# A change to a kernel

A Trainium2 kernel in raw Bass for eight cores. Each change is traced through the code before it is run; then its result is given, and at the end why.

## The inputs

From the reference program:

~~~python
kernel_name = 'mk_adaln_d1_jaxref_1024_0f520a'
def setup_inputs(seed: int = 0):
    np.random.seed(seed)
    _w = jnp.asarray
    def _L0_attn_setup():
        import math
        import jax, jax.numpy as jnp
        import numpy as np
        NUM_BUCKETS = 32
        MAX_DISTANCE = 128
        HEADS = 16
        D_MODEL = 1024
        SEQ = 1024
        BATCH = 4
        SCALE = (D_MODEL // HEADS) ** (-0.5)
        def _rel_pos_bucket_causal(seq_len):
            pos = jnp.arange(seq_len)
            n = jnp.maximum(pos[:, None] - pos[None, :], 0)
            max_exact = NUM_BUCKETS // 2
            val_large = max_exact + (jnp.log(jnp.maximum(n, 1).astype(jnp.float32) / max_exact) / math.log(MAX_DISTANCE / max_exact) * (NUM_BUCKETS - max_exact)).astype(jnp.int32)
            val_large = jnp.minimum(val_large, NUM_BUCKETS - 1)
            return jnp.where(n < max_exact, n, val_large)
        key = jax.random.key(seed)
        ks = jax.random.split(key, 6)
        s = 0.02
        return {'x': jax.random.normal(ks[0], (BATCH, SEQ, D_MODEL), jnp.float32), 'Wq': jax.random.normal(ks[1], (D_MODEL, D_MODEL), jnp.float32) * s, 'bq': jnp.zeros((D_MODEL,), jnp.float32), 'Wk': jax.random.normal(ks[2], (D_MODEL, D_MODEL), jnp.float32) * s, 'bk': jnp.zeros((D_MODEL,), jnp.float32), 'Wv': jax.random.normal(ks[3], (D_MODEL, D_MODEL), jnp.float32) * s, 'bv': jnp.zeros((D_MODEL,), jnp.float32), 'Wo': jax.random.normal(ks[4], (D_MODEL, D_MODEL), jnp.float32) * s, 'bo': jnp.zeros((D_MODEL,), jnp.float32), 'rel_emb': jax.random.normal(ks[5], (NUM_BUCKETS, HEADS), jnp.float32) * s}
    _L0_attn_in = _L0_attn_setup()
    def _L0_ffn_setup():
        import jax, jax.numpy as jnp
        import numpy as np
        IN_F = 1024
        OUT_F = 1024
        B, S = (8, 4096)
        def _pack_ternary(tern):
            enc = (tern + 1.0).astype(jnp.int32).reshape(-1)
            return (enc[0::4] | enc[1::4] << 2 | enc[2::4] << 4 | enc[3::4] << 6).astype(jnp.int32)
        key = jax.random.key(seed)
        kx, kw = jax.random.split(key)
        x = jax.random.normal(kx, (B, S, IN_F), dtype=jnp.float32)
        w = jax.random.normal(kw, (OUT_F, IN_F), dtype=jnp.float32) * 0.02
        scale = jnp.maximum(jnp.mean(jnp.abs(w)), 1e-05)
        wn = w / scale
        tern = jnp.sign(wn) * (jnp.abs(wn) > 0.5).astype(jnp.float32)
        packed = _pack_ternary(tern)
        bias = jnp.zeros((OUT_F,), dtype=jnp.float32)
        return {'x': x, 'packed_weight': packed, 'weight_scale': scale.reshape(1), 'bias': bias}
    _L0_ffn_in = _L0_ffn_setup()
    _L0_c = _w((lambda *s: np.random.randn(*s).astype(np.float32) * 0.05)(8, 1024))
    _L0_wmod = _w((lambda *s: np.random.randn(*s).astype(np.float32) * 0.05)(1024, 6 * 1024) * (1024 ** -0.5))
    _d = {
        "L0_attn_x": _L0_attn_in["x"],
        "L0_attn_Wq": _L0_attn_in["Wq"],
        "L0_attn_bq": _L0_attn_in["bq"],
        "L0_attn_Wk": _L0_attn_in["Wk"],
        "L0_attn_bk": _L0_attn_in["bk"],
        "L0_attn_Wv": _L0_attn_in["Wv"],
        "L0_attn_bv": _L0_attn_in["bv"],
        "L0_attn_Wo": _L0_attn_in["Wo"],
        "L0_attn_bo": _L0_attn_in["bo"],
        "L0_attn_rel_emb": _L0_attn_in["rel_emb"],
        "L0_ffn_packed_weight": _L0_ffn_in["packed_weight"],
        "L0_ffn_weight_scale": _L0_ffn_in["weight_scale"],
        "L0_ffn_bias": _L0_ffn_in["bias"],
        "L0_c": _L0_c,
        "L0_wmod": _L0_wmod,
    }
    _x0 = _d["L0_attn_x"]
    _d["L0_attn_x"] = jax.random.normal(jax.random.fold_in(jax.random.key(seed), 1), (8, 2048, 1024), dtype=_x0.dtype)
    del _x0
    return _d
~~~

## The kernel

This version passes the check below. Parts that the changes do not touch are left out, as marked.

~~~python
import math
from contextlib import ExitStack
import ml_dtypes
import numpy as np
import concourse.bass as bass
import concourse.mybir as mybir
from concourse.ap import AP
from concourse.bass_utils import run_bass_kernel_spmd
F32 = mybir.dt.float32
F32R = mybir.dt.float32r
BF16 = mybir.dt.bfloat16
F16 = mybir.dt.float16
# ... lines 13 to 16 left out
SEQ = 2048
D = 1024
NH = 16
NT = SEQ // 128
NCH = D // 128
NP = NH // 2
NQC = SEQ // 512
# ... lines 24 to 28 left out
MULTIPLY = (12, 14, 18, 24)
STEPS = [(qc, d, kt) for qc in range(NQC) for d in range(NP) for kt in range(4 * qc + 4)]
STEP_NO = {s: i for i, s in enumerate(STEPS)}
NEAR = [s for s in STEPS if s[2] - 4 * s[0] >= -1]
NEAR_NO = {s: i for i, s in enumerate(NEAR)}
PSUM_KINDS = ("T1", "K", "Q", "V", "O", "T2", "F", "MG", "WB", "SD")
def _blk(qc, d, which):
    return BLOCK_NO[which, max(qc, 1), d]
# ... lines 37 to 50 stand in the diff
            ("O", t + 3, 0), ("OE", t + 2, 0), ("OE", t + 2, 1), ("Z2", t + 1), ("QZ", t), ("O", t + 3, 1),
            ("H2", t + 1), ("T2", t), ("Z2", t + 2), ("QZ", t + 1), ("B", t), ("OE", t + 3, 0), ("OE", t + 3, 1),
            ("F", t, 0), ("F", t, 1), ("H2", t + 2), ("T2", t + 1), ("Z2", t + 3), ("B", t + 1), ("QZ", t + 2),
            ("F", t + 1, 0), ("F", t + 1, 1), ("H2", t + 3), ("T2", t + 2), ("B", t + 2), ("QZ", t + 3),
            ("F", t + 2, 0), ("F", t + 2, 1), ("B", t + 3), ("T2", t + 3), ("F", t + 3, 0), ("F", t + 3, 1)]
def _project(pr):
    more = [t for t in (2 * pr + 2, 2 * pr + 3) if t < NT]
# ... lines 58 to 115 stand in the diff
def _make_order():
    order = []
    blocks, loads = [], []
    def put_out(item):
        order.append(("out", item))
        if item[0] == "O" and item[2] == 1:
            order.append(("R2", item[1]))
        if item[0] == "F" and item[2] == 1:
            order.append(("ST", item[1]))
            if item[1] + 3 < NT - 1:
# ... lines 126 to 169 stand in the diff
            if item[0] == "Z1":
# ... lines 171 to 188 stand in the diff
    loads.clear()
    end = len(STEPS) - 1
    order += [("SU", end), ("NM", end)]
    for item in AFTER:
        order.append(item)
        if item[0] == "OE":
            put_out(("O", *item[1:]))
        elif item[0] == "RB":
            order.append(("NX", end))
        elif item[0] in PSUM_KINDS and item[0] != "O":
            put_out(item)
    return order
# ... lines 201 to 215 stand in the diff
HT_BY_A = [i[1] for i in ORDER if i[0] == "out" and i[1][0] == "T1" and i[1] not in HT_BY_V]
MG_READ = [2, 4, 6, 8, 9, 10, 11, 12]
PAIRS_BEFORE = {s: sum(1 for c, d, kt in STEPS[:s] if kt == 4 * c + 3) for s in range(len(STEPS))}
# ... lines 219 to 230 left out
def build_nc():
# ... lines 232 to 241 left out
    bqc_d = dt("bqc", [128, 8], F32, kind="ExternalInput")
    bkc_d = dt("bkc", [128, 8], F32, kind="ExternalInput")
# ... lines 244 to 256 left out
    def place(name, shape, dtp, offset):
        return nc.alloc_sbuf_tensor_at(name, shape, dtp, offset=offset)
    def sb(name, shape, dtp):
        size = {F32: 4, F32R: 4, I32: 4, BF16: 2, F16: 2}[dtp] * int(np.prod(shape[1:]))
        at = state["at"]
        state["at"] = at + -(-size // 32) * 32
        return place(name, shape, dtp, at), at
    with ExitStack() as ctx:
        sK, at_k = sb("sK", [128, NQC, NP, 512], BF16)
        sV, at_v = sb("sV", [128, NT, NH, 65], BF16)
        sQ0, at_q0 = sb("sQ0", [128, NP, 512], BF16)
        sQ1, _ = sb("sQ1", [128, NP, 512], BF16)
        sQ = [sQ0, sQ1]
        hT0, _ = sb("hT0", [128, NCH, 512], BF16)
        sz, _ = sb("sz", [128, 2, D], BF16)
        wv, _ = sb("wv_s", [128, 2, NCH, 512], BF16)
        wo, at_wo = sb("wo_s", [128, NCH, D], BF16)
# ... lines 274 to 280 stand in the diff
        q16, at_q = sb("q16", [128, D], F16)
# ... lines 282 to 290 stand in the diff
        srb, _ = sb("srb", [128, 2, 512], BF16)
        eye, _ = sb("eye_s", [128, 128], BF16)
        eyeh, _ = sb("eyeh_s", [128, 128], F16)
        sbqc, _ = sb("sbqc", [128, 8], F32)
        sbkc, _ = sb("sbkc", [128, 8], F32)
        sbvc, _ = sb("sbvc", [128, 8], F32)
        sccol, _ = sb("sccol", [128, 8], F32)
        ssil, _ = sb("ssil", [128, 8], F32)
        csil2, _ = sb("csil2", [128, 8, 2], F32R)
        a1c, _ = sb("a1c", [128, 16], F32)
        swsc, _ = sb("swsc", [128, 1], F32)
        pwr, _ = sb("pwr", [128, 1], F32)
        bv16, _ = sb("bv16", [128, 8], BF16)
        ones, _ = sb("ones", [1, 128], BF16)
        one2, _ = sb("one2", [1, 2], F32R)
        st6, _ = sb("st6", [128, 2, 2, 6], F32)
        st2, _ = sb("st2", [128, 2, 2], F32)
        rstd, _ = sb("rstd", [128, 2], F32)
        snm, _ = sb("snm", [128, 2], F32)
        st6b, _ = sb("st6b", [128, 2, 2, 6], F32)
        st2b, _ = sb("st2b", [128, 2, 2], F32)
        rstdb, _ = sb("rstdb", [128, 2], F32)
        snmb, _ = sb("snmb", [128, 2], F32)
        sam, _ = sb("sam", [128, 2], F32)
        srm, _ = sb("srm", [128, 2], F32)
        srs, _ = sb("srs", [128, 2], F32)
        skap, _ = sb("skap", [128, 4], F32)
# ... lines 318 to 323 left out
        ssr = place("ssr", [1, 2, 512], F32R, at_wqk)
# ... lines 325 to 345 left out
        p_o = ps("p_o", [128, 1024])
        p_f = [ps(f"p_f{i}", [128, 512]) for i in range(2)]
        def out_of(item, dtp=F32):
            b = BANK[item]
            n = 512 if dtp == F32 else 1024
            if b < 2:
                return p_f[b].bitcast(dtp)[:] if dtp != F32 else p_f[b][:]
            t = p_s[(b - 2) // 2]
            t = t.bitcast(dtp) if dtp != F32 else t
            return t[:, n * (b % 2):n * (b % 2) + n]
# ... lines 356 to 361 left out
        l_ccol, l_bqc, l_bkc, l_bvc, l_wsc = (sem(n) for n in ("l_ccol", "l_bqc", "l_bkc", "l_bvc", "l_wsc"))
# ... lines 363 to 365 left out
        l_wv0, l_wv1, l_bo, l_fb, l_pk, l_out = (sem(n) for n in ("l_wv0", "l_wv1", "l_bo", "l_fb", "l_pk", "l_out"))
# ... lines 367 to 370 left out
        l_wqk = [sem(f"l_wqk{i}") for i in range(12)]
        l_den, l_rec = sem("l_den"), sem("l_rec")
        l_rb = [sem(f"l_rb{i}") for i in range(2)]
        l_wst = [sem(f"l_wst{i}") for i in range(2)]
        t_tau, t_m1, t_ht, t_k, t_q, t_v = (sem(n) for n in ("t_tau", "t_m1", "t_ht", "t_k", "t_q", "t_v"))
        t_wb, t_s, t_pv, t_o, t_t2, t_f = (sem(n) for n in ("t_wb", "t_s", "t_pv", "t_o", "t_t2", "t_f"))
        t_mk, t_sd, t_rb = sem("t_mk"), sem("t_sd"), sem("t_rb")
        v_set, a_sil, a_tau, v_m1, v_ht, v_k, v_q, a_v = (
            sem(n) for n in ("v_set", "a_sil", "a_tau", "v_m1", "v_ht", "v_k", "v_q", "a_v"))
        v_bn1, v_st1, g_r1, a_z1, a_ht = (sem(n) for n in ("v_bn1", "v_st1", "g_r1", "a_z1", "a_ht"))
        a_p, v_p, a_sum, v_num, v_rec, v_nrm = (sem(n) for n in ("a_p", "v_p", "a_sum", "v_num", "v_rec", "v_nrm"))
        v_mg, v_gat, v_wo, v_un, v_wf, v_bo, v_ca, v_cb, v_one = (
# ... lines 383 to 388 left out
        def out_wait(e, g):
            if g[0] == "T1" and g in HT_BY_V:
                e.wait_ge(v_ht, 4 * (HT_BY_V.index(g) + 1))
            elif g[0] == "T1":
                e.wait_ge(a_ht, 4 * (HT_BY_A.index(g) + 1))
            elif g[0] == "K":
                e.wait_ge(v_k, NTH[g])
            elif g[0] == "Q":
                e.wait_ge(v_q, NTH[g])
            elif g[0] == "V":
                e.wait_ge(a_v, NTH[g])
            elif g[0] == "MG":
                e.wait_ge(v_mg, MG_READ[g[1]])
            elif g[0] == "WB":
                e.wait_ge(v_ca, NTH[g])
            elif g[0] == "SD":
                e.wait_ge(v_rec, 2 * NP * NQC - 1)
            elif g[0] == "O":
                e.wait_ge(v_o, NTH[g])
            elif g[0] == "T2" and g[1] < 12:
                e.wait_ge(v_qt, NTH[g])
            elif g[0] == "T2":
                e.wait_ge(a_qt, NTH[g] - 12)
            elif g[0] == "F":
                e.wait_ge(v_y, NTH[g])
        def columns_wait(e, pr):
            e.wait_ge(v_ht, 4 * sum(1 for g in HT_BY_V if g[1] <= pr))
            e.wait_ge(a_ht, 4 * sum(1 for g in HT_BY_A if g[1] <= pr))
# ... lines 417 to 426 left out
        def tensor(e):
            def bank(item, dtp=F32):
                if BANK[item] >= 2 and item[0] in ("O", "SD", "T2", "F"):
                    e.wait_ge(a_p, len(STEPS))
                if PREV[item] is not None:
                    out_wait(e, PREV[item])
                return out_of(item, dtp)
            e.wait_ge(l_rel, 16)
            e.wait_ge(l_oh, 16)
            e.matmul(p_o[0:16, 0:128], srel[:], soh[:], start=True, stop=True).then_inc(t_tau, 1)
            def first_columns(j):
                if j == 0:
                    e.wait_ge(v_set, 5)
                elif j == 4:
                    e.wait_ge(v_set, 6)
# ... lines 442 to 448 left out
            def transposes(pr, g):
                pb = bank(("T1", pr, g), BF16)
                e.wait_ge(a_z1, 2 * pr + 2)
                if pr == 0:
                    e.wait_ge(l_eye, 16)
                for ci in range(4):
                    for i in range(2):
# ... lines 456 to 484 stand in the diff
                        c = 2 * k + i
# ... lines 486 to 499 stand in the diff
                if kt == 0:
                    e.wait_ge(v_q, NTH[("Q", qc, d)])
                if kt % 4 == 0:
                    e.wait_ge(v_k, NTH[("K", kt // 4, d)])
                if s >= 2:
                    e.wait_ge(a_p, s - 1)
                else:
                    for g in GROUPS:
                        if BANK[g] >= 2 and ORDER.index(g) < FIRST_QK:
                            out_wait(e, g)
# ... lines 510 to 515 left out
            def weighted(s):
                qc, d, kt = STEPS[s]
                qoff = max(0, 128 * kt - 512 * qc)
                if STEPS[s] in NEAR_NO:
                    e.wait_ge(v_p, NEAR_NO[STEPS[s]] + 1)
                else:
                    e.wait_ge(a_p, s + 1)
                e.wait_ge(a_v, NTH[("V", kt, d // 4)])
                if s == 0:
                    e.wait_ge(v_set, 1)
                if STEPS[s] == (3, 0, 12):
                    e.wait_ge(v_one, 1)
                if kt == 0 and s:
# ... lines 529 to 549 stand in the diff
                    e.wait_ge(v_nrm, NP * NQC + 1)
                e.matmul(out_of(("O", t, half)), sQ[1][:, NCH - 1, 128 * (t % 4):128 * (t % 4 + 1)],
                         wo[:, NCH - 1, 512 * half:512 * (half + 1)], start=False, stop=True).then_inc(t_o, 1)
            def sums_by_rows():
                pb = bank(("SD",))
                e.wait_ge(a_sum, NP * NQC)
                e.wait_ge(v_set, 13)
# ... lines 557 to 560 left out
            def inverses_for_all():
                e.wait_ge(v_rec, 2 * NP * NQC)
                e.wait_ge(v_num, 2 * NP * NQC)
# ... lines 564 to 567 left out
            def transposed_integers(t):
                pb = bank(("T2", t), F16)
                e.wait_ge(a_q, t + 1)
                if t == 0:
                    e.wait_ge(l_eyeh, 16)
# ... lines 573 to 608 stand in the diff
                    sums_by_rows()
                elif item[0] == "RB":
# ... lines 611 to 618 stand in the diff
            e.memset(stau[:, 0:127], -1e30).then_inc(v_set, 1)
            e.memset(stau[:, 240:384], 0.0).then_inc(v_set, 1)
            e.wait_ge(a_sil, 1)
            e.tensor_copy(csil2[:], ssil[:].unsqueeze(2).to_broadcast([128, 8, 2])).then_inc(v_set, 1)
            e.wait_ge(t_tau, 1)
            e.tensor_copy(st5[:], p_o[0:16, 0:128]).then_inc(v_set, 1)
            e.wait_ge(v_set, 6)
            e.tensor_scalar(st5[:], st5[:], st5[:, 127:128], None, ALU.subtract).then_inc(v_set, 1)
            e.wait_ge(v_set, 7)
            e.tensor_copy(stau[:, 127:240], st5[:, 0:113]).then_inc(v_set, 1)
            e.wait_ge(a_tau, 1)
            e.tensor_copy(staub[:], stau[:]).then_inc(v_set, 1)
            e.tensor_copy(csilb[:], ssil[:].unsqueeze(2).to_broadcast([128, 8, 128])).then_inc(v_set, 1)
            e.memset(ones[:], 1.0).then_inc(v_set, 1)
            e.memset(sinv[0:1, 0:2], 1.0).then_inc(v_set, 1)
            e.wait_ge(v_set, 12)
            e.tensor_copy(one2[:], sinv[0:1, 0:2]).then_inc(v_set, 1)
# ... lines 636 to 650 left out
            def out_transposes(pr, g):
                qc = pr // 2
                pb = out_of(("T1", pr, g), BF16)
# ... lines 654 to 670 left out
                e.tensor_scalar(sK[:, qc, d, :], out_of(("K", qc, d)),
                                sbkc[:, d:d + 1], None, ALU.add).then_inc(v_k, 1)
# ... lines 673 to 678 left out
                e.tensor_scalar(sQ[qc % 2][:, d, :], out_of(("Q", qc, d)),
                                sbqc[:, d:d + 1], None, ALU.add).then_inc(v_q, 1)
            def out_rows(g):
                row, half = g // 2, g % 2
                pb = out_of(("MG", g))
# ... lines 684 to 739 left out
            def out_bias_row(half):
                e.wait_ge(t_wb, half + 1)
                e.wait_ge(v_bo, 1)
                e.tensor_add(cAr[:, 512 * half:512 * (half + 1)], out_of(("WB", half))[0:1, :],
                             brow[:, 512 * half:512 * (half + 1)]).then_inc(v_ca, 1)
            def last_ones():
                e.wait_ge(v_cb, 1)
                e.wait_ge(v_wf, 8)
                e.memset(sV[:, 12:16, :, 64:65], 1.0).then_inc(v_one, 1)
            def near(s):
                if STEPS[s] not in NEAR_NO:
                    return
                qc, d, kt = STEPS[s]
                if qc == 0 and kt == 0 and d in (0, 2):
                    e.wait_ge(l_E[d // 2], 16)
# ... lines 755 to 761 stand in the diff
                e.wait_ge(t_pv, s + 1)
                for hb in (0, 1):
                    o = 64 * hb
                    e.tensor_copy(sQ[qc % 2][o:o + 64, d, :], p_o[0:64, 512 * hb:512 * (hb + 1)]).then_inc(v_num, 1)
            def invert(s):
                n = PAIRS_BEFORE[s]
                e.wait_ge(l_den, 16 * (n + 1))
                e.reciprocal(sinv[:], sden[:]).then_inc(v_rec, 1)
# ... lines 770 to 773 left out
            def invert_last():
                n = NP * NQC - 1
                e.wait_ge(t_sd, 1)
                e.reciprocal(sinv[:], out_of(("SD",))[:, 0:16].rearrange("p (i o) -> p i o", o=2)[:, :, 0]).then_inc(v_rec, 1)
# ... lines 778 to 799 left out
                e.tensor_add(x, x, out_of(("O", t, half))).then_inc(v_o, 1)
# ... lines 801 to 838 left out
                e.tensor_scalar(qT[:, t % 2, :], out_of(("T2", t), F16),
                                float(ROUND), None, ALU.subtract).then_inc(v_qt, 1)
# ... lines 841 to 845 left out
                e.scalar_tensor_tensor(xr(t)[:, cols], out_of(("F", t, half)), skap[:, t % 4:t % 4 + 1], xr(t)[:, cols],
                                       ALU.mult, ALU.add).then_inc(v_y, 1)
# ... lines 848 to 895 left out
        def scalar(e):
            e.wait_ge(l_ccol, 16)
            e.activation(ssil[:], sccol[:], AF.Silu, bias=F0, scale=F1).then_inc(a_sil, 1)
            e.wait_ge(v_set, 8)
            e.activation(stau[:], stau[:], AF.Exp, bias=F0, scale=F1).then_inc(a_tau, 1)
            def exponentials(s):
# ... lines 902 to 910 stand in the diff
                n = PAIRS_BEFORE[s]
                e.wait_ge(t_pv, s + 1)
                if n == NP * NQC - 1:
                    e.wait_ge(t_k, NP * NQC)
# ... lines 915 to 921 stand in the diff
                if t >= 2:
                    e.wait_ge(t_ht, NTH[("T1", t // 2 - 1, 1)])
                e.activation(sz[:, t % 2, :], x1(t), AF.Identity, scale=rstd[:, t % 2:t % 2 + 1],
                             bias=snm[:, t % 2:t % 2 + 1]).then_inc(a_z1, 1)
            def out_transposes(pr):
                qc = pr // 2
                pb = out_of(("T1", pr, 1), BF16)
                e.wait_ge(t_ht, NTH[("T1", pr, 1)])
# ... lines 930 to 948 left out
            def out_values(t, half):
# ... lines 950 to 952 left out
                pb = out_of(("V", t, half)).rearrange("p (h c) -> p h c", c=64)
# ... lines 954 to 977 left out
        def gpsimd(e):
# ... lines 979 to 982 left out
            def load_block(n):
                which, _, d = BLOCKS[n]
# ... lines 985 to 995 left out
            def norm(t, stats, scale, shift, done, ready, free):
# ... lines 997 to 1006 left out
                e.tensor_scalar(shift[:, b], stats[:, t % 2, 0:1], scale[:, b], -1.0,
                                ALU.mult, ALU.mult).then_inc(done, 1)
            def next_block(which, qc, d):
                n = _blk(qc, d, which)
                after = [m for m in range(n + 1, len(BLOCKS)) if BLOCK_AT[m] == BLOCK_AT[n]][:1]
                for m in after:
                    e.wait_ge((t_k, t_q)[which], NTH[("KQ"[which], qc, d)])
# ... lines 1014 to 1022 left out
            for item in ORDER:
                if item[0] == "L1":
                    norm(item[1], st2, rstd, snm, g_r1, v_st1, a_z1)
                elif item[0] == "LD":
                    next_block("KQ".index(item[1]), *item[2:])
                elif item[0] == "LM":
                    for n in range(4):
# ... lines 1030 to 1042 stand in the diff
                e.dma_start(out=xr(t), in_=x_in[128 * t:128 * (t + 1), :]).then_inc(l_x2[t % 3 if t < NT - 1 else 3], 16)
            for t in range(4):
                load_x(t)
            e.dma_start(out=eye[:], in_=eye_d[:]).then_inc(l_eye, 16)
            e.wait_ge(v_set, 9)
# ... lines 1048 to 1050 left out
                    [heads.stop - heads.start, 128, 384])).then_inc(l_tau[i], 16)
            def load_table(i, heads):
                e.wait_ge(l_tau[i], 16)
# ... lines 1054 to 1061 stand in the diff
            load_table(0, slice(0, 4))
            load_x(6)
            load_x(7)
# ... lines 1065 to 1068 left out
            e.dma_start(out=swsc[:], in_=AP(wsc_d, 0, [[0, 128], [1, 1]])).then_inc(l_wsc, 16)
            def sums_to_columns(s):
                n = PAIRS_BEFORE[s]
# ... lines 1072 to 1078 stand in the diff
                if n >= 2:
                    e.wait_ge(l_rb[n % 2], 16 * (n // 2))
                e.dma_start(out=drec[n % 2].rearrange("h (p j) -> (h p) j", j=8), in_=srec[:]).then_inc(l_rec, 16)
            def inverses_to_all(s):
                n = PAIRS_BEFORE[s]
                e.wait_ge(l_rec, 16 * (n + 1))
                if n >= 2:
                    e.wait_ge(v_nrm, n - 1)
                e.dma_start(out=srb[:, n % 2, :],
                            in_=AP(drec, 1024 * (n % 2), [[512, 2], [0, 64], [1, 512]])).then_inc(l_rb[n % 2], 16)
            for item in ORDER:
# ... lines 1090 to 1093 left out
                elif item[0] == "Z1" and 6 <= item[1] < NT - 2:
                    t = item[1] + 2
                    e.wait_ge(a_z1, t - 1 if t >= 10 else t - 7)
# ... lines 1097 to 1108 stand in the diff
                elif item[0] == "WOF" and item[1] + 2 < NCH:
                    c = item[1] + 2
                    e.wait_ge(v_wo, c - 1)
                    e.dma_start(out=wst[:, c % 2, :], in_=wo_d[128 * c:128 * (c + 1), :]).then_inc(l_wst[c % 2], 16)
                elif item[0] == "X2":
# ... lines 1114 to 1116 left out
                    elif t == 2:
                        e.wait_ge(v_ca, 2)
                    elif t < NT - 1:
                        e.wait_ge(l_out, 16 * (t - 2))
                    else:
                        e.wait_ge(a_z1, NT - 1)
# ... lines 1123 to 1127 left out
            e.wait_ge(l_out, 16 * NT)
# ... lines 1129 to 1140 left out
def kernel(L0_attn_x, L0_attn_Wq, L0_attn_bq, L0_attn_Wk, L0_attn_bk,
# ... lines 1142 to 1149 left out
    blocks = [f32(w).T.reshape(8, 128, 8, 128).transpose(2, 1, 0, 3) for w in (L0_attn_Wk, L0_attn_Wq)]
# ... lines 1151 to 1156 left out
    late = wm[:, :, [2, 5, 4, 3]].reshape(4, 2, 128, 4, 2, 512)
# ... lines 1158 to 1174 left out
~~~

## The check

Each version is built for the chip and then run in the instruction-level simulator with its race detector on. The run must end, and the outputs must be finite and agree with the reference within bounds. A version can fail by a data race, a semaphore race, a deadlock, NaN or inf, wrong values, a read of memory that it has not written, or a refusal by the build. The simulator fills memory that was never written with NaN and refuses most reads of bytes that still belong to an earlier tile.

## Change 1, to the kernel above

~~~diff
--- before.py
+++ after.py
@@ -37,14 +37,13 @@
 def _feed_forward(qc, between):
     t = 4 * qc
     b = [list(x) for x in between]
-    return [("O", t, 0), ("O", t, 1), *b[0],
-            ("O", t + 1, 0), ("Z2", t), ("O", t + 1, 1), *b[1], ("H2", t),
-            ("O", t + 2, 0), ("Z2", t + 1), ("QZ", t), ("O", t + 2, 1), *b[2], ("H2", t + 1), ("B", t),
-            ("T2", t), ("Z2", t + 2), ("F", t, 0), ("QZ", t + 1), ("F", t, 1), ("H2", t + 2), ("B", t + 1), *b[3],
-            ("T2", t + 1), ("F", t + 1, 0), ("QZ", t + 2), ("F", t + 1, 1), ("B", t + 2), *b[4],
-            ("O", t + 3, 0), ("O", t + 3, 1), *b[5],
-            ("T2", t + 2), ("Z2", t + 3), ("F", t + 2, 0), ("F", t + 2, 1), ("H2", t + 3),
-            *b[6], ("QZ", t + 3), ("B", t + 3), *b[7], ("T2", t + 3), ("F", t + 3, 0), ("F", t + 3, 1)]
+    return [("O", t, 0), ("O", t, 1), *b[0], ("O", t + 1, 0), ("Z2", t), ("O", t + 1, 1), ("H2", t),
+            ("O", t + 2, 0), ("Z2", t + 1), ("QZ", t), ("O", t + 2, 1), ("H2", t + 1), ("B", t), *b[1],
+            ("T2", t), ("QZ", t + 1), ("Z2", t + 2), *b[2], ("H2", t + 2), ("B", t + 1),
+            ("T2", t + 1), ("F", t, 0), ("F", t, 1), ("QZ", t + 2), ("T2", t + 2), ("B", t + 2),
+            ("F", t + 1, 0), ("F", t + 1, 1), *b[3], ("O", t + 3, 0), ("O", t + 3, 1),
+            ("F", t + 2, 0), ("Z2", t + 3), ("F", t + 2, 1), ("H2", t + 3), *b[4], ("QZ", t + 3), *b[5],
+            ("T2", t + 3), ("B", t + 3), *b[6], ("F", t + 3, 0), ("F", t + 3, 1)]
 def _last_feed_forward(t):
     return [("O", t, 0), ("O", t, 1), ("SD",), ("O", t + 1, 0), ("RB",), ("O", t + 1, 1), ("O", t + 2, 0),
             ("OE", t, 0), ("OE", t, 1), ("O", t + 2, 1), ("OE", t + 1, 0), ("OE", t + 1, 1), ("Z2", t), ("H2", t),
@@ -58,58 +57,59 @@
     return [("T1", pr, 0), ("T1", pr, 1)] + [("L1", t) for t in more] + [("Z1", t) for t in more]
 def _values(t):
     return [("V", t, 0), ("V", t, 1)]
-COST = {"T1": 0.7, "K": 1.74, "Q": 1.74, "V": 1.74, "O": 1.74, "F": 1.74, "T2": 0.7, "MG": 2.0, "WB": 1.74}
-def _spread(seq, slots, first_weight):
-    hold = MULTIPLY[STEPS[slots[0]][0]]
+COST = {"T1": 0.6, "T2": 0.6}
+PARTS = 4
+def _parts(seq):
+    out = []
+    for item in seq:
+        if item[0] in COST:
+            out.append((item, COST[item[0]]))
+        elif item[0] in PSUM_KINDS:
+            out += [(("part", item, i), 0.435) for i in range(PARTS)]
+        else:
+            out.append((item, 0.0))
+    return out
+def _spread(seq, qc, first_weight):
+    slots = [s for s, step in enumerate(STEPS) if step[0] == qc and s % 2 == 0]
     weight = [first_weight if STEPS[s][2] == 0 else 1.0 for s in slots]
-    total = sum(COST.get(i[0], 0.0) for i in seq)
+    todo = _parts(seq)
+    total = sum(cost for _, cost in todo)
     out = {s: [] for s in slots}
-    todo = list(seq)
     done, upto = 0.0, 0.0
-    for i, (s, wt) in enumerate(zip(slots, weight)):
+    for s, wt in zip(slots, weight):
         upto += wt * total / sum(weight)
-        while todo and not (todo[0][0] == "O" and i <= hold) and done < upto - 0.5 * COST.get(todo[0][0], 0.0):
-            done += COST.get(todo[0][0], 0.0)
-            out[s].append(todo.pop(0))
-    out[slots[-1]] += todo
+        while todo and done < upto - 0.5 * todo[0][1]:
+            item, cost = todo[0]
+            if item[0] == "part" and item[1][0] == "O" and s - slots[0] <= MULTIPLY[qc]:
+                break
+            done += cost
+            out[s].append(todo.pop(0)[0])
+    out[slots[-1]] += [item for item, _ in todo]
     return out
 def _make_plan():
     before = [("L1", 0), ("L1", 1), ("Z1", 0), ("Z1", 1), ("M1", 0), ("M1", 1), ("M1", 2), ("M1", 3)] + _project(0)
     before += [("M1", 4), ("M1", 5), ("T1", 1, 0), ("T1", 1, 1), ("M1", 6), ("M1", 7)]
-    before += [("K", 0, 0), ("Q", 0, 0), ("L1", 4), ("L1", 5)] + [("V", t, 0) for t in range(4)]
-    before += [("Z1", 4), ("Z1", 5)]
-    slots = [[s for s, step in enumerate(STEPS) if step[0] == qc] for qc in range(NQC)]
-    w0 = [
-        [[("K", 0, 1), ("Q", 0, 1)], _project(2) + [("V", 0, 1)], [("V", 1, 1), ("V", 2, 1)], _project(3)],
-        [[("V", 3, 1), ("K", 0, 2)], [("Q", 0, 2), ("K", 1, 0)], [("Q", 1, 0), ("K", 1, 1)], [("Q", 1, 1)]],
-    ]
-    late = [("V", t, half) for t in range(4, 8) for half in (0, 1)]
-    for d in range(2, NP):
-        if d + 1 < NP:
-            w0.append([[("K", 1, d), ("K", 0, d + 1)], [("Q", 0, d + 1), ("Q", 1, d)], [late.pop(0)],
-                       [("MG", d - 2)] if d < 6 else [late.pop(0)]])
-        else:
-            w0.append([[("K", 1, d), late.pop(0)], [("Q", 1, d)], [], [("MG", d - 3)]])
-    w0[NP - 1][1] += late
-    fill = {slots[0][4 * d + i]: w0[d][i] for d in range(NP) for i in range(4)}
-    k2 = [("K", 2, d) for d in range(NP)]
-    q2 = [("Q", 2, d) for d in range(NP)]
+    before += [("K", 0, 0), ("Q", 0, 0)] + [("V", t, 0) for t in range(4)]
+    k0, q0, k1, q1, k2, q2, k3, q3 = ([(which, qc, d) for d in range(NP)] for qc in range(NQC) for which in "KQ")
+    v = [("V", t, half) for t in range(NT) for half in (0, 1)]
+    mg = [("MG", g) for g in range(8)]
+    seq = [k0[1], q0[1], ("L1", 4), ("L1", 5), ("Z1", 4), ("Z1", 5), k0[2], q0[2], v[1]] + _project(2)
+    seq += [k0[3], q0[3], v[3]] + _project(3) + [v[5], k0[4], q0[4], mg[0], v[7], k1[0], q1[0], k0[5], q0[5]]
+    seq += [k1[1], q1[1], mg[1], k1[2], q1[2], k0[6], q0[6], v[8], v[9], k1[3], q1[3], mg[2], k0[7], q0[7], v[10]]
+    seq += [k1[4], q1[4], v[11], mg[3], v[12], k1[5], q1[5], v[13], k1[6], q1[6], v[14], mg[4], k1[7], q1[7], v[15]]
+    fill = _spread(seq, 0, 1.0)
     wof = [("WOF", c) for c in range(NCH)]
-    seq = _project(4) + [("PK", 4)] + _values(8) + [("PK", 5), ("MG", 5), wof[0]] + _values(9) + [wof[1], ("PK", 6)]
-    seq += _project(5) + [wof[2], ("PK", 7), ("V", 10, 0), ("MG", 6), wof[3], ("V", 10, 1), ("BO",),
-                          ("V", 11, 0), wof[4], ("V", 11, 1), ("MG", 7), wof[5], k2[0], k2[1], wof[6], k2[2], wof[7]]
-    seq += [k2[3], ("WB", 0), ("PK", 0), ("WB", 1), ("PK", 1), ("FB",), ("X2", 0), ("X2", 1), ("X2", 2), k2[4],
-            ("PK", 2), k2[5], ("PK", 3), k2[6], ("ON",)]
-    seq += _feed_forward(0, [[k2[7]], [], [], [], [], q2[0:2], q2[2:4], q2[4:5]]) + q2[5:]
-    fill |= _spread(seq, slots[1], 2.5)
-    k3 = [("K", 3, d) for d in range(NP)]
-    q3 = [("Q", 3, d) for d in range(NP)]
-    seq = _project(6) + _values(12) + _project(7) + _values(13) + _values(14) + _values(15) + k3[:3]
-    seq += _feed_forward(1, [[], k3[3:4], [], [], k3[4:5], q3[0:1], q3[1:2], []]) + q3[2:4]
-    fill |= _spread(seq, slots[2], 3.0)
-    seq = q3[4:5] + k3[5:6] + q3[5:6] + k3[6:7]
-    seq += _feed_forward(2, [q3[6:7], [], k3[7:8], q3[7:8], [], [], [], []])
-    fill |= _spread(seq, slots[3], 5.0)
+    seq = _project(4) + [("PK", 4), v[16], v[17], ("PK", 5), mg[5], wof[0], v[18], wof[1], v[19], ("PK", 6)]
+    seq += _project(5) + [wof[2], ("PK", 7), v[20], mg[6], wof[3], v[21], ("BO",), wof[4], v[22], wof[5], v[23],
+                          mg[7], wof[6], k2[0], wof[7], k2[1], ("PK", 0), k2[2], ("PK", 1)]
+    seq += [("WB", 0), ("PK", 2), ("WB", 1), ("FB",), ("X2", 0), ("X2", 1), ("X2", 2), k2[3], ("PK", 3), ("ON",)]
+    seq += _feed_forward(0, [[k2[4]], [k2[5]], [k2[6]], [k2[7]], q2[0:2], q2[2:4], q2[4:5]]) + q2[5:]
+    fill |= _spread(seq, 1, 1.5)
+    seq = _project(6) + v[24:26] + _project(7) + v[26:32] + k3[:1]
+    seq += _feed_forward(1, [[], [k3[1]], [k3[2]], [k3[3]], [q3[0]], [q3[1]], [q3[2]]])
+    fill |= _spread(seq, 2, 2.0)
+    seq = [q3[3], k3[4], q3[4], k3[5], q3[5]] + _feed_forward(2, [[], [k3[6]], [q3[6]], [k3[7]], [q3[7]], [], []])
+    fill |= _spread(seq, 3, 2.0)
     after = _last_feed_forward(12)
     return before, fill, after
 BEFORE, FILL, AFTER = _make_plan()
@@ -126,44 +126,34 @@
                 loads.append(("X2", item[1] + 3))
             if item[1] == 9:
                 loads.append(("X2", NT - 1))
-    held = []
     for item in BEFORE:
         order.append(item)
-        if item[0] == "T1":
-            held.append(item)
-        elif item[0] == "M1" and item[1] % 4 == 3:
+        if item[0] == "M1" and item[1] % 4 == 3:
             order.append(("out", item))
-        elif item[0] in PSUM_KINDS:
+        elif item[0] in PSUM_KINDS and item[0] != "T1":
             put_out(item)
         if item == ("M1", 5):
             order.append(("LM",))
+        if item == ("T1", 1, 1):
+            put_out(("T1", 0, 0))
+            put_out(("T1", 1, 0))
         if item == ("M1", 7):
-            for t1 in sorted(held, key=lambda i: i[2]):
-                put_out(t1)
+            put_out(("T1", 0, 1))
+            put_out(("T1", 1, 1))
     late = []
     later = {}
     order += [("QK", 0), ("QK", 1)]
-    for s, (qc, d, kt) in enumerate(STEPS):
-        by_two = qc < NQC - 1
-        if not by_two and s + 2 < len(STEPS):
-            order.append(("QK", s + 2))
-        if s % 2 == 0 or not by_two:
-            order += [("EX", s), ("EM", s)]
+    for s in range(0, len(STEPS), 2):
+        qc, _, kt = STEPS[s]
+        order += [("EX", s), ("EM", s)]
         if kt == 0 and s:
             order += [("SU", s - 1), ("NM", s - 1)]
             later.setdefault(s + INVERT[qc], []).append(("NR", s - 1))
             later.setdefault(s + INVERT[qc] + 2, []).append(("NB", s - 1))
             later.setdefault(s + MULTIPLY[qc], []).append(("NX", s - 1))
-        if s % 2 == 0 and by_two:
-            order += [("EX", s + 1), ("EM", s + 1)]
-        for item in late:
-            if item[0] == "Z1":
-                order.append(item)
-            else:
-                put_out(item)
-        late = []
-        order += later.pop(s, [])
-        order += blocks + loads
+        order += [("EX", s + 1), ("EM", s + 1)]
+        order += late + later.pop(s, []) + later.pop(s + 1, []) + blocks + loads
+        late.clear()
         blocks.clear()
         loads.clear()
         for item in FILL[s]:
@@ -171,18 +161,13 @@
                 late.append(item)
                 continue
             order.append(item)
-            if item[0] in "KQ" and item[1] > 0:
-                blocks.append(("LD", *item))
-            if item[0] == "V" or item[0] == "T1" and item[2] == 1:
-                late.append(item)
+            if item[0] == "part" and item[2] == PARTS - 1:
+                put_out(item[1])
+                if item[1][0] in "KQ" and item[1][1] > 0:
+                    blocks.append(("LD", *item[1]))
             elif item[0] in PSUM_KINDS:
                 put_out(item)
-        if not by_two:
-            order.append(("PV", s))
-        elif s % 2:
-            order += [("QK", s + 1), ("QK", s + 2), ("PV", s - 1), ("PV", s)]
-    for item in late:
-        put_out(item)
+        order += [("QK", i) for i in (s + 2, s + 3) if i < len(STEPS)] + [("PV", s), ("PV", s + 1)]
     for s in sorted(later):
         order += later[s]
     order += blocks + loads
@@ -201,15 +186,16 @@
 ORDER = _make_order()
 FIRST_QK = ORDER.index(("QK", 0))
 LAST_PV = ORDER.index(("PV", len(STEPS) - 1))
-GROUPS = [i for i in ORDER if i[0] in PSUM_KINDS]
-BLOCK_NO = {("KQ".index(i[0]), *i[1:]): n for n, i in enumerate([i for i in ORDER if i[0] in "KQ" and i[1] > 0])}
+BEGIN = {i[1] if i[0] == "part" else i: n for n, i in enumerate(ORDER)
+         if i[0] in PSUM_KINDS or i[0] == "part" and i[2] == 0}
+GROUPS = list(BEGIN)
+BLOCK_NO = {("KQ".index(i[0]), *i[1:]): n for n, i in enumerate([g for g in GROUPS if g[0] in "KQ" and g[1] > 0])}
 BLOCKS = list(BLOCK_NO)
 BLOCK_AT = [n if n < 12 else n % 4 for n in range(len(BLOCKS))]
 BLOCK_USE = [BLOCK_AT[:n + 1].count(BLOCK_AT[n]) for n in range(len(BLOCKS))]
 BANK = {}
-for _i, _g in enumerate(ORDER):
-    if _g[0] in PSUM_KINDS:
-        BANK[_g] = len(BANK) % 6 if _i < FIRST_QK else len(BANK) % 2 if _i < LAST_PV else (len(BANK) - 1) % 6
+for _g, _i in BEGIN.items():
+    BANK[_g] = len(BANK) % 6 if _i < FIRST_QK else len(BANK) % 2 if _i < LAST_PV else (len(BANK) - 1) % 6
 PREV = {g: next((h for h in reversed(GROUPS[:n]) if BANK[h] == BANK[g]), None) for n, g in enumerate(GROUPS)}
 NTH = {g: sum(1 for h in GROUPS[:n + 1] if h[0] == g[0]) for n, g in enumerate(GROUPS)}
 HT_BY_V = [i[1] for i in ORDER if i[0] == "out" and i[1][0] == "T1" and (i[1][2] == 0 or i[1][1] == 1)]
@@ -274,7 +260,7 @@
         wf, at_wf = sb("wf_s", [128, NCH, D], BF16)
         wqk, at_wqk = sb("wqk_s", [128, 4, D], BF16)
         sE, _ = sb("sE", [128, NH, 240], BF16)
-        sP, _ = sb("sP", [128, 3, 2, 512], BF16)
+        sP, _ = sb("sP", [128, 4, 2, 512], BF16)
         sx, _ = sb("sx", [128, 2, D], F32)
         x2, at_x2 = sb("x2", [128, 3, D], F32)
         h2, at_h2 = sb("h2", [128, 2, D], BF16)
@@ -282,9 +268,10 @@
         qT, _ = sb("qT", [128, 2, D], BF16)
         a2r, at_r = sb("a2r", [128, D], BF16)
         b2r, _ = sb("b2r", [128, D], BF16)
-        cAr, _ = sb("cAr", [1, D], BF16)
         cBr, _ = sb("cBr", [128, D], BF16)
-        ssum, _ = sb("ssum", [1, 2, 512], F32)
+        rows4, at_rows = sb("rows", [128, 2, 512], F32)
+        ssum = rows4[64:65, :, :]
+        cAr = place("cAr", [1, D], BF16, at_rows)
         sden, _ = sb("sden", [128, 8], F32)
         sinv, _ = sb("sinv", [128, 8], F32)
         srec, _ = sb("srec", [128, 8], BF16)
@@ -456,29 +443,38 @@
                         m = e.transpose(pb[:, 256 * ci + 128 * i:256 * ci + 128 * (i + 1)],
                                         sz[:, i, 128 * (4 * g + ci):128 * (4 * g + ci + 1)], eye[:])
                 m.then_inc(t_ht, 1)
-            def keys_or_queries(which, qc, d):
-                pb = bank(("KQ"[which], qc, d))
+            def keys_or_queries(which, qc, d, first, end):
+                item = ("KQ"[which], qc, d)
                 n = _blk(qc, d, which)
-                e.wait_ge(l_wqk[BLOCK_AT[n]], 16 * BLOCK_USE[n])
-                columns_wait(e, 2 * qc + 1)
-                for c in range(NCH):
+                if first == 0:
+                    bank(item)
+                    e.wait_ge(l_wqk[BLOCK_AT[n]], 16 * BLOCK_USE[n])
+                    columns_wait(e, 2 * qc + 1)
+                pb = out_of(item)
+                for c in range(first, end):
                     m = e.matmul(pb, wblk[BLOCK_AT[n]][:, 128 * c:128 * (c + 1)], hT(qc)[:, c, :],
                                  start=(c == 0), stop=(c == NCH - 1))
-                m.then_inc((t_k, t_q)[which], 1)
-            def values(t, half):
-                pb = bank(("V", t, half))
-                columns_wait(e, t // 2)
-                if t == 0:
-                    e.wait_ge((l_wv0, l_wv1)[half], 16)
+                if end == NCH:
+                    m.then_inc((t_k, t_q)[which], 1)
+            def values(t, half, first, end):
+                if first == 0:
+                    bank(("V", t, half))
+                    columns_wait(e, t // 2)
+                    if t == 0:
+                        e.wait_ge((l_wv0, l_wv1)[half], 16)
+                pb = out_of(("V", t, half))
                 i = t % 4
-                for c in range(NCH):
+                for c in range(first, end):
                     m = e.matmul(pb, hT(t // 4)[:, c, 128 * i:128 * (i + 1)],
                                  wv[:, half, c, :], start=(c == 0), stop=(c == NCH - 1))
-                m.then_inc(t_v, 1)
-            def rows(g):
-                pb = bank(("MG", g))
-                e.wait_ge(v_set, 10)
-                for k in range(4):
+                if end == NCH:
+                    m.then_inc(t_v, 1)
+            def rows(g, first, end):
+                if first == 0:
+                    bank(("MG", g))
+                    e.wait_ge(v_set, 10)
+                pb = out_of(("MG", g))
+                for k in range(first // 2, end // 2):
                     n = 4 * g + k
                     e.wait_ge(l_wmb[n % 4], 16 * (n // 4 + 1))
                     for i in range(2):
@@ -486,14 +482,17 @@
                         m = e.matmul(pb, csilb[:, c, :], wmb[n % 4][:, 512 * i:512 * (i + 1)],
                                      start=(c == 0), stop=(c == NCH - 1))
                     m.then_inc(t_mk, 1)
-            def bias_row(half):
-                pb = bank(("WB", half))
-                e.wait_ge(v_set, 14)
-                e.wait_ge(v_wo, NCH)
-                for c in range(NCH):
+            def bias_row(half, first, end):
+                if first == 0:
+                    bank(("WB", half))
+                    e.wait_ge(v_set, 14)
+                    e.wait_ge(v_wo, NCH)
+                pb = out_of(("WB", half))
+                for c in range(first, end):
                     m = e.matmul(pb[0:1, :], bv16[:, c:c + 1], wo[:, c, 512 * half:512 * (half + 1)],
                                  start=(c == 0), stop=(c == NCH - 1))
-                m.then_inc(t_wb, 1)
+                if end == NCH:
+                    m.then_inc(t_wb, 1)
             def scores(s):
                 qc, d, kt = STEPS[s]
                 qoff = max(0, 128 * kt - 512 * qc)
@@ -529,21 +528,24 @@
                     e.wait_ge(v_num, 2 * PAIRS_BEFORE[s])
                     e.wait_ge(a_sum, PAIRS_BEFORE[s])
                 for hb in (0, 1):
-                    m = e.matmul(p_o[0:65, 512 * hb + qoff:512 * (hb + 1)], sV[:, kt, 2 * d + hb, :], sP[:, s % 3, hb, qoff:512],
+                    m = e.matmul(p_o[0:65, 512 * hb + qoff:512 * (hb + 1)], sV[:, kt, 2 * d + hb, :], sP[:, s % 4, hb, qoff:512],
                                  start=(kt == 0), stop=(kt == 4 * qc + 3))
                 m.then_inc(t_pv, 1)
-            def projected(t, half):
-                pb = bank(("O", t, half))
+            def projected(t, half, first, end):
                 qc = t // 4
-                if t == 0:
-                    e.wait_ge(v_ca, 2)
+                if first == 0:
+                    bank(("O", t, half))
+                    if t == 0:
+                        e.wait_ge(v_ca, 2)
+                    e.wait_ge(v_nrm, NP * qc + (NP if qc < 3 else NP - 1))
                 i = t % 4
-                e.matmul(pb, ones[:], cAr[0:1, 512 * half:512 * (half + 1)], start=True, stop=False)
-                e.wait_ge(v_nrm, NP * qc + (NP if qc < 3 else NP - 1))
-                for c in range(NCH if qc < 3 else NCH - 1):
+                pb = out_of(("O", t, half))
+                if first == 0:
+                    e.matmul(pb, ones[:], cAr[0:1, 512 * half:512 * (half + 1)], start=True, stop=False)
+                for c in range(first, end):
                     m = e.matmul(pb, sQ[qc % 2][:, c, 128 * i:128 * (i + 1)],
                                  wo[:, c, 512 * half:512 * (half + 1)], start=False, stop=(c == NCH - 1))
-                if qc < 3:
+                if end == NCH:
                     m.then_inc(t_o, 1)
             def projected_end(t, half):
                 if half == 0 and t == 12:
@@ -573,36 +575,44 @@
                 for c in range(NCH):
                     m = e.transpose(pb[:, 128 * c:128 * (c + 1)], q16[:, 128 * c:128 * (c + 1)], eyeh[:])
                 m.then_inc(t_t2, 1)
-            def ternary(t, half):
-                pb = bank(("F", t, half))
-                out_wait(e, ("T2", t))
-                if t == 0:
-                    e.wait_ge(v_wf, 8)
-                for c in range(NCH):
+            def ternary(t, half, first, end):
+                if first == 0:
+                    bank(("F", t, half))
+                    out_wait(e, ("T2", t))
+                    if t == 0:
+                        e.wait_ge(v_wf, 8)
+                pb = out_of(("F", t, half))
+                for c in range(first, end):
                     m = e.matmul(pb, qT[:, t % 2, 128 * c:128 * (c + 1)],
                                  wf[:, c, 512 * half:512 * (half + 1)], start=(c == 0), stop=(c == NCH - 1))
-                m.then_inc(t_f, 1)
+                if end == NCH:
+                    m.then_inc(t_f, 1)
+            def group(item, first=0, end=NCH):
+                if item[0] == "K":
+                    keys_or_queries(0, *item[1:], first, end)
+                elif item[0] == "Q":
+                    keys_or_queries(1, *item[1:], first, end)
+                elif item[0] == "V":
+                    values(*item[1:], first, end)
+                elif item[0] == "MG":
+                    rows(item[1], first, end)
+                elif item[0] == "WB":
+                    bias_row(item[1], first, end)
+                elif item[0] == "O":
+                    projected(*item[1:], first, end)
+                elif item[0] == "F":
+                    ternary(*item[1:], first, end)
             for item in ORDER:
-                if item[0] == "M1":
+                if item[0] == "part":
+                    group(item[1], 2 * item[2], 2 * item[2] + 2)
+                elif item[0] == "M1":
                     first_columns(item[1])
                 elif item[0] == "T1":
                     transposes(*item[1:])
-                elif item[0] == "K":
-                    keys_or_queries(0, *item[1:])
-                elif item[0] == "Q":
-                    keys_or_queries(1, *item[1:])
-                elif item[0] == "V":
-                    values(*item[1:])
-                elif item[0] == "MG":
-                    rows(item[1])
-                elif item[0] == "WB":
-                    bias_row(item[1])
                 elif item[0] == "QK":
                     scores(item[1])
                 elif item[0] == "PV":
                     weighted(item[1])
-                elif item[0] == "O":
-                    projected(*item[1:])
                 elif item[0] == "OE":
                     projected_end(*item[1:])
                 elif item[0] == "SD":
@@ -611,8 +621,10 @@
                     inverses_for_all()
                 elif item[0] == "T2":
                     transposed_integers(item[1])
-                elif item[0] == "F":
-                    ternary(*item[1:])
+                elif item[0] == "O":
+                    group(item, 0, NCH if item[1] < 12 else NCH - 1)
+                else:
+                    group(item)
         def vector(e):
             e.memset(sV[:, 0:12, :, 64:65], 1.0).then_inc(v_set, 1)
             e.memset(pwr[:], -0.5).then_inc(v_set, 1)
@@ -755,7 +767,7 @@
                 e.wait_ge(a_p, s + 1)
                 j = kt - 4 * qc
                 lo, width, skip = (128 * j, min(240, 512 - 128 * j), 0) if j >= 0 else (0, 112, 128)
-                e.tensor_mul(sP[:, s % 3, :, lo:lo + width], sP[:, s % 3, :, lo:lo + width],
+                e.tensor_mul(sP[:, s % 4, :, lo:lo + width], sP[:, s % 4, :, lo:lo + width],
                              sE[:, 2 * d:2 * d + 2, skip:skip + width]).then_inc(v_p, 1)
             def numerators(s):
                 qc, d, _ = STEPS[s]
@@ -902,9 +914,9 @@
                 qc, d, kt = STEPS[s]
                 qoff = max(0, 128 * kt - 512 * qc)
                 e.wait_ge(t_s, s + 1)
-                if s >= 3:
-                    e.wait_ge(t_pv, s - 2)
-                e.activation(sP[:, s % 3, :, qoff:512],
+                if s >= 4:
+                    e.wait_ge(t_pv, s - 3)
+                e.activation(sP[:, s % 4, :, qoff:512],
                              p_s[s % 2][:].rearrange("p (h j) -> p h j", h=2)[:, :, qoff:512],
                              AF.Exp, bias=EXPB, scale=F1).then_inc(a_p, 1)
             def sums(s):
@@ -915,7 +927,7 @@
                     e.wait_ge(t_q, NP * NQC)
                 elif n:
                     e.wait_ge(l_den, 16 * n)
-                e.activation(ssum[:] if n < NP * NQC - 1 else ssr[:], p_o[64:65, :].rearrange("p (h j) -> p h j", h=2),
+                e.activation(ssum if n < NP * NQC - 1 else ssr[:], p_o[64:65, :].rearrange("p (h j) -> p h j", h=2),
                              AF.Identity, bias=F0, scale=F1).then_inc(a_sum, 1)
             def rows1(t):
                 e.wait_ge(g_r1, 3 * t + 3)
@@ -1030,13 +1042,15 @@
                         load_rows(n)
                     for n in range(8, 12):
                         load_block(n)
-                elif item[0] == "MG":
-                    for n in range(4 * item[1] + 4, min(4 * item[1] + 8, 32)):
+                elif item[0] == "out" and item[1][0] == "MG":
+                    for n in range(4 * item[1][1] + 4, min(4 * item[1][1] + 8, 32)):
                         load_rows(n)
                 elif item[0] == "R2":
                     norm(item[1], st2b, rstdb, snmb, g_r2, v_st2, a_z2)
         def sync(e):
             e.dma_start(out=sccol[:], in_=ccol_d[:]).then_inc(l_ccol, 16)
+            e.dma_start(out=sbkc[:], in_=bkc_d[:]).then_inc(l_bkc, 16)
+            e.dma_start(out=sbqc[:], in_=bqc_d[:]).then_inc(l_bqc, 16)
             def load_x(t):
                 e.dma_start(out=x1(t), in_=x_in[128 * t:128 * (t + 1), :]).then_inc(l_xl[t % 8], 16)
             def load_x2(t):
@@ -1054,8 +1068,6 @@
                 e.dma_start(out=sE[:, heads, :], in_=AP(dtau, 128 * 384 * heads.start + 127, [
                     [383, 128], [128 * 384, heads.stop - heads.start], [1, 240]])).then_inc(l_E[i], 16)
             spread_table(0, slice(0, 4))
-            e.dma_start(out=sbkc[:], in_=bkc_d[:]).then_inc(l_bkc, 16)
-            e.dma_start(out=sbqc[:], in_=bqc_d[:]).then_inc(l_bqc, 16)
             e.wait_ge(t_m1, 6)
             load_x(4)
             load_x(5)
@@ -1072,7 +1084,7 @@
                 e.wait_ge(a_sum, n + 1)
                 if n:
                     e.wait_ge(v_rec, 2 * n - 1)
-                e.dma_start(out=sden[:], in_=ssum[:].rearrange("o h j -> o (h j)")).then_inc(l_den, 16)
+                e.dma_start(out=sden[:], in_=ssum.rearrange("o h j -> o (h j)")).then_inc(l_den, 16)
             def inverses_to_rows(s):
                 n = PAIRS_BEFORE[s]
                 e.wait_ge(v_rec, 2 * n + 2)
@@ -1097,12 +1109,12 @@
                     load_x(t)
                 elif item[0] == "NB":
                     inverses_to_all(item[1])
-                elif item == ("Q", 1, 0):
+                elif item == ("out", ("Q", 1, 0)):
                     e.wait_ge(t_m1, 8)
                     for c in (0, 1):
                         e.dma_start(out=wst[:, c, :], in_=wo_d[128 * c:128 * (c + 1), :]).then_inc(l_wst[c], 16)
                     e.dma_start(out=pk[:], in_=pk_d[:]).then_inc(l_pk, 16)
-                elif item == ("Q", 1, 2):
+                elif item == ("out", ("Q", 1, 2)):
                     e.wait_ge(a_z1, 6)
                     e.dma_start(out=brow[:], in_=bor_d[:]).then_inc(l_bo, 16)
                     e.dma_start(out=fbr[:], in_=AP(fbr_d, 0, [[0, 128], [1, D]])).then_inc(l_fb, 16)
~~~

### Trace

1. Hunks in order.
 - `_feed_forward`: new interleaving of O, Z2, QZ, H2, B, T2, F, with seven `between` lists instead of eight.
 - `COST`/`_parts`/`_spread`: PE groups are cut into four parts of 0.435, T1/T2 cost 0.6; slots are the even steps of one `qc`; O is held up to `MULTIPLY[qc]`.
 - `_make_plan`: new sequences per `qc`.
 - `_make_order`: T1 outputs in the prologue move; the loop goes by two steps for every `qc`; a group's output follows its last part.
 - `BEGIN`, `GROUPS`, `BLOCK_NO`, `BANK`: taken from part 0.
 - SBUF: `sP` three slots to four; `ssum` becomes partition 64 of `rows`; `cAr` is placed at the same offset.
 - PE bodies take `first, end`; waits at part 0, increments at the last part, except in `rows`, which waits for `l_wmb` and increments `t_mk` in every part.
 - Vector, scalar: `s % 4`; `t_pv` wait `s - 3`.
 - GpSimd and sync: triggers become `("out", ...)`; the `sbkc`/`sbqc` loads move to the front.

2. SBUF. `sP` grows by 2*512*2 = 2048 bytes per partition. `cAr` (2048) and `ssum` (4096) become one 4096-byte tensor, so the sum is unchanged. `cAr` is `[1, D]` at partition 0, while `ssum = rows4[64:65, :, :]` is partition 64. Do they share bytes? Same offsets, different partitions, so no. The scalar write goes from `p_o[64:65, :]` to partition 64, and the DMA reads that same AP. Closed.

3. `sP` ring. EX(s) writes slot `s % 4` after `t_pv >= s - 3`, which counts PV(0) to PV(s-4), the previous users of that slot. For s=4 it waits for PV(0). The loop issues EX(s), EX(s+1) and, at the end, QK(s+2), QK(s+3), PV(s), PV(s+1). QK(s+2) waits `a_p >= s+1`, which EX(s) gives. No cycle here.

4. Parts. `rows` with first=0,2,4,6 runs k=0,1,2,3, each with two c values, so all eight are covered and `t_mk` still rises by four. The other bodies cover c=0..7 once. `_spread` keeps sequence order, so no other group opens in the two fill banks between the parts of one group. Does `ORDER.index(g)` in `scores` raise for a group that exists only as parts? The test `BANK[g] >= 2` comes first; fill groups have bank `% 2`, so only whole items reach `index`. Closed.

5. Prologue. T1 outputs with g=0 now precede `("out", ("M1", 7))`. If the vector output waits for both M1 outputs, this would stop. The waits of `out_transposes` are left out, so this point stays undecided and is not used.

6. Fill of qc=0. Sequence cost: 47 groups * 1.74 + 4 * 0.6 = 84.18 over 16 equal slots, 5.26 each. `k0[1]`, `q0[1]`, Z1 4/5 and `k0[2]` fall in slot 0. T1(2,*) and Z1 6/7 fall in slot 1 (s=2), after the late Z1 4/5 of that iteration. T1(3,0) begins at 15.12 < 15.78 - 0.3, so it is in slot 2 (s=4), after Z1 6/7. Hence T1 never precedes its Z1.

7. Are K and Q of qc=0 in time? QK(4d) is put at the end of iteration 4d-2, slot 2d-1. `q0[3]` ends in slot 2 (limit 5), `q0[5]` near 32.0 in slot 6 (limit 9), `q0[7]` near 56 in slot 10 (limit 13). All precede. Weight block 12 (K1 6) reuses place 0 after K(1,0), which precedes `k0[6]` in the sequence. Closed.

8. qc=1 and qc=2. All of `q1`, `k1` lie in fill 0, all of `q2`, `k2` in fill 1; `k3[0..3]` and `q3[0..2]` lie in fill 2. The first QK of each of those qc values therefore finds its inputs earlier in the order.

9. qc=3 is again, like qc=0, a fill that makes its own queries. The sequence is `[q3[3], k3[4], q3[4], k3[5], q3[5]]` and then `_feed_forward(2, [[], [k3[6]], [q3[6]], [k3[7]], [q3[7]], [], []])`. There are 9 K/Q, 8 O and 8 F groups: 25 * 1.74 = 43.5, plus 4 * 0.6 = 2.4, total 45.9. The slots are 64 (128 steps by two), eight of them with `kt == 0` weighing 2.0, so total weight 72.

10. Query limits. `scores` has `if kt == 0: e.wait_ge(v_q, NTH[("Q", qc, d)])`. Relative step 16d is put at the end of relative iteration 16d-2, slot 8d-1.
 - `q3[3]` comes first, limit slot 23: fine.
 - `q3[5]` ends at 8.7, near slot 12, limit 39: fine.
 - `q3[6]` ends at 5+6+2 = 13 groups and one T2: 22.62+0.6 = 23.22, weight 36.4, slot 32, limit 47: fine.
 - `q3[7]` has limit slot 55.

11. Position of `q3[7]` (`b[4]`). Before it stand 5 groups, O of t to t+2 (6), `k3[6]`, `q3[6]`, F of t and t+1 (4), `k3[7]`, O of t+3 (2), F of t+2 (2): 22 groups = 38.28. T2 of t, t+1, t+2 adds 1.8. `q3[7]` starts at done = 40.08 and ends at 41.82.

12. Through slot 55 the weight is 56 + 7 = 63 (extra weight at slots 0, 8, ..., 48). `upto` = 63/72 * 45.9 = 40.16. The first part needs `done < upto - 0.5 * 0.435`: 40.08 < 39.945 is false. No part of `q3[7]` is in slot 55. Slot 56 has upto 65/72 * 45.9 = 41.44. The last part needs 41.385 < upto - 0.2175, so upto above 41.60, which is slot 57 (42.07). The O hold can only delay this, never advance it.

13. Consequence on the queue. `order += [("QK", i) for i in (s + 2, s + 3) if i < len(STEPS)]` at relative s=110 puts QK of step 112, which is (3, 7, 0), before any part of `("Q", 3, 7)`. PE emits that wait for `v_q >= NTH[("Q", 3, 7)]` = 32. Only 31 queries have been output by then. Increment 32 comes from the vector engine's `sQ` copy after `t_q`, and that comes from PE's own instructions behind the wait. PE instructions carry their waits in program order; the Trainium skill states that MATMULs start and complete in program order, with only weight loads pulled ahead. Nothing else raises `v_q`. The wait never ends.

14. Remaining places. `k3[7]` is needed at kt=12 (relative step 124, slot 60) and is complete well earlier. The sync triggers on `("out", ("Q", 1, 0))` and `("out", ("Q", 1, 2))`, and GpSimd's on `("out", ("MG", g))`, exist in the order. WB, PK and FB keep their needed sources by the printed waits. Other alias waits are left out.

15. Ranking. The cycle of step 13 is certain on every schedule, because it sits in PE's own program order; the prologue question of step 5 is only possible, and would also be a stall. The forecast is a deadlock at the first scores of the last head pair of the last query chunk.

Verdict before the run: it deadlocks (chance of passing: 4 in 100).

### Result

The version deadlocked.

~~~text
DeadlockException: Deadlock detected!
simulate(): machine quiescent with 5 timeline(s) still parked — deadlock:
  Core 0: DVE waits for PE, PE waits for DVE.
  Core 0: DVE is stuck at I-6500 (EventSemaphore, just before kernel.py:777): t_pv (Sem169) is 302 and must be >= 304. PE I-4583 (Matmult, kernel.py:531) would add 1, but comes 11 instructions after I-4572, where PE is stuck; 17 more instructions would add to it.
  Core 0: PE is stuck at I-4572 (EventSemaphore, just before kernel.py:511): v_q (Sem182) is 31 and must be >= 32. DVE I-6504 (TensorScalarPtr, kernel.py:691) would add 1, but comes 4 instructions after I-6500, where DVE is stuck.
  Core 0: SP is stuck at I-8782 (EventSemaphore, just before kernel.py:1087): a_sum (Sem191) is 30 and must be >= 31. ACT I-7932 (Activation, kernel.py:930) would add 1, but comes 5 instructions after I-7927, where ACT is stuck; 1 more instruction would add to it.
  Core 0: ACT is stuck at I-7927 (EventSemaphore, just before kernel.py:919): t_s (Sem168) is 304 and must be >= 305. PE I-4576 (Matmult, kernel.py:511) would add 1, but comes 4 instructions after I-4572, where PE is stuck; 15 more instructions would add to it.
  Core 0: PL is stuck at I-8378 (EventSemaphore, just before kernel.py:1015): v_st2 (Sem206) is 12 and must be >= 13. DVE I-6564 (BNStatsAggregate, kernel.py:819) would add 1, but comes 64 instructions after I-6500, where DVE is stuck; 3 more instructions would add to it.
~~~

## Trying a fix

Steps 12 and 13 found it: PE I-4572, before line 511, waits for v_q 32 and has 31, ahead of every part of ("Q", 3, 7). The repair must finish that group by slot 55; moving q3[7] from b[4] to b[3], behind k3[7], does so and keeps block order.

~~~diff
--- before.py
+++ after.py
@@ -109,5 +109,5 @@
     seq += _feed_forward(1, [[], [k3[1]], [k3[2]], [k3[3]], [q3[0]], [q3[1]], [q3[2]]])
     fill |= _spread(seq, 2, 2.0)
-    seq = [q3[3], k3[4], q3[4], k3[5], q3[5]] + _feed_forward(2, [[], [k3[6]], [q3[6]], [k3[7]], [q3[7]], [], []])
+    seq = [q3[3], k3[4], q3[4], k3[5], q3[5]] + _feed_forward(2, [[], [k3[6]], [q3[6]], [k3[7], q3[7]], [], [], []])
     fill |= _spread(seq, 3, 2.0)
     after = _last_feed_forward(12)
~~~

Before q3[7] now stand 18 groups and three T2, 33.12. Its last part needs upto above 34.64; slot 48 gives 56/72 * 45.9 = 35.7, seven slots before the limit. K and Q order, and so BLOCK_AT, stays. The two-bank parity changes for the four groups that q3[7] passes, but each PREV output still comes earlier. The main risk is a fault in the tail that the stall hid. Chance of passing: 85 in 100.

The patched version passed the check.

The passing run confirms that this fault is gone and that the tail it hid is clean; the patched version was not run on a chip. The patch cures the order and adds no wait. It gives up a filler: in the last chunk no projection stands between `("H2", t + 3)` and `("QZ", t + 3)`. A deadline for Q groups inside `_spread` could mend it too, with a larger patch (not run).

## Why change 1 failed

The rule comes from the code and the message: a queue cannot pass its own wait, so every part of a query group must stand in PE's queue before the first scores that wait for it, and its output must not stand behind work that depends on those scores or on what follows them in PE's queue. `_spread` balances cost and knows no such limit. Before the change `*b[3]` carried this query behind 14 groups and one T2. The waits are part of the program, so a chip would be expected to hang too (not run).

The trace in hindsight. The verdict was right. Steps 11 to 13 decided it; 40.08 against 39.945 recounts correctly. Step 13 traces the missing increment only through the Q matmuls behind PE's wait; the message shows DVE held first by `t_pv`, 302 of 304. Both paths return to the same PE wait. One false place: step 14 says "relative step 124, slot 60"; QK 124 is appended at relative step 122, slot 61, and `k3[7]` is still early. Step 5 rested on left-out lines; the run got past that prologue, so no stall arose there. Step 14 also credits PK and FB to "the printed waits", but the code that runs them is left out, so that claim could not be checked from the print; the patched version passed with them unchanged.

To carry over. When a generated schedule moves producer groups among consumers on one in-order queue, compute for each producer the slot of its last part and of the first instruction that waits for its result, above all in the chunk that makes its own inputs.
